# A change to a kernel

A Trainium2 kernel in raw Bass. Each change is traced through the code before it is run; then its result is given, and at the end why.

## The kernel

This version passes the check below. Parts that the changes do not touch are left out, as marked.

~~~python
import concourse.bass as bass
from concourse import mybir
from contextlib import ExitStack
F32 = mybir.dt.float32
F32R = mybir.dt.float32r
F16 = mybir.dt.float16
I32 = mybir.dt.int32
ALU = mybir.AluOpType
ACT = mybir.ActivationFunctionType
AX = mybir.AxisListType
P = 128
N = 1250
D = 1024
E = 20000
NT = -(-N // P)
NP = NT * P
TAIL = N - (NT - 1) * P
KD = D // P
HALF = 512
R = 8
# ... lines 21 to 24 left out
SB = 32
NS = NP // SB
CA = EC + NT
CH2 = CA // 2
WG = -(-NS // 3)
LQ = -(-((E + NP + NS * (P - 1)) // P) // 4)
LS = 4 * LQ
CW = NP // 4
# ... lines 33 to 35 left out
AL = 320
PUTS_A1 = 72
BF16 = mybir.dt.bfloat16
QT = 4
QE = QT * P
# ... lines 41 to 46 stand in the diff
class Phase(ExitStack):
    def __init__(self, nc):
        super().__init__()
        self.nc, self.sems = nc, []
        self.callback(self.clear)
    def sem(self, name):
        self.sems.append(self.nc.alloc_semaphore(name))
        return self.sems[-1]
# ... lines 55 to 57 left out
class Count:
    def __init__(self, sem):
        self.sem, self.n = sem, 0
# ... lines 61 to 64 left out
class LayerNormRelu:
    def __init__(self, ctx, nc, tag, ps, deep=2, bufs=None):
        def sem(name):
            return ctx.sem(f"{tag}_{name}")
        def sb(name, shape, dt):
            return ctx.enter_context(nc.sbuf_tensor(f"{tag}_{name}", shape, dt))
        self.nc, self.ps, self.deep = nc, ps, deep
        self.h, self.hi, self.lo = bufs if bufs is not None else (
            sb("h", [P, 2, D], F32), sb("hi", [P, 2, KD, P], F32R), sb("lo", [P, 2, KD, P], F32R))
# ... lines 74 to 76 left out
        self.lo_ready = sem("lo_ready")
        self.used = sem("used")
        self.h_read = sem("h_read")
    def turn(self, pe, ident, b):
        pe.wait_ge(self.h_ready, b + 1)
        for half in range(2):
            if b >= self.deep:
                pe.wait_ge(self.lo_ready, 2 * (b - self.deep) + half + 1)
# ... lines 85 to 88 left out
    def part_hi(self, act, b):
        for half in range(2):
            act.wait_ge(self.turned, 2 * b + half + 1)
            if b >= 2 and half == 0:
                act.wait_ge(self.used, b - 1)
            self.nc.scalar.activation(self.hi[:, b % 2, 4 * half:4 * half + 4, :].rearrange("p k n -> p (k n)"),
                                      self.ps[2 * (b % self.deep) + half][:, :], ACT.Copy).then_inc(self.hi_ready, 1)
    def part_lo(self, dve, b):
        for half in range(2):
            dve.wait_ge(self.hi_ready, 2 * b + half + 1)
            self.nc.vector.tensor_tensor(self.lo[:, b % 2, 4 * half:4 * half + 4, :].rearrange("p k n -> p (k n)"),
                                         self.ps[2 * (b % self.deep) + half][:, :],
                                         self.hi[:, b % 2, 4 * half:4 * half + 4, :].rearrange("p k n -> p (k n)").bitcast(F32),
                                         ALU.subtract).then_inc(self.lo_ready, 1)
    def product(self, pe, b, w_hi, w_lo, banks, width=D, w_ready=None, between=None):
# ... lines 104 to 118 left out
class Norm:
    def __init__(self, nc, sb):
        self.nc = nc
        self.parts, self.mv = sb("parts", [P, NT, 2, 6]), sb("mv", [P, NT, 2])
        self.var, self.std = sb("var", [P, NT]), sb("std", [P, NT])
        self.rstd, self.shift = sb("rstd", [P, NT]), sb("shift", [P, NT])
    def begin(self, ctx, tag):
        self.s_var, self.s_std = ctx.sem(tag + "_var"), ctx.sem(tag + "_std")
        self.s_rstd, self.s_ready = ctx.sem(tag + "_rstd"), ctx.sem(tag + "_norm_ready")
# ... lines 128 to 138 left out
    def part_var(self, cols):
        self.nc.vector.tensor_scalar_add(self.var[:, cols], self.mv[:, cols, 1], LN_EPS).then_inc(self.s_var, 1)
    def part_vector(self, dve, cols, i):
        dve.wait_ge(self.s_std, i + 1)
        self.nc.vector.reciprocal(self.rstd[:, cols], self.std[:, cols]).then_inc(self.s_rstd, 1)
        dve.wait_ge(self.s_rstd, i + 1)
        self.nc.vector.scalar_tensor_tensor(out=self.shift[:, cols], in0=self.mv[:, cols, 0], scalar=-1.0, in1=self.rstd[:, cols],
                                            op0=ALU.mult, op1=ALU.mult).then_inc(self.s_ready, 1)
    def part_scalar(self, act, cols, i):
        act.wait_ge(self.s_var, i + 1)
        self.nc.scalar.activation(self.std[:, cols], self.var[:, cols], ACT.Sqrt).then_inc(self.s_std, 1)
    def scalar(self, act):
        act.wait_ge(self.s_var, 1)
        self.nc.scalar.activation(self.std[:, :], self.var[:, :], ACT.Sqrt).then_inc(self.s_std, 1)
        act.wait_ge(self.s_ready, 1)
def act_h(nc, act, ln, X, s, b):
    if b >= 2:
        act.wait_ge(ln.turned, 2 * (b - 2) + 2)
    nc.scalar.activation(ln.h[:, b % 2, :], X[:, b, :], ACT.Relu, bias=s.shift[:, b:b + 1],
                         scale=s.rstd[:, b:b + 1]).then_inc(ln.h_ready, 1)
class Weights:
    def __init__(self, ctx, nc, tag, dram, width=D, slots=4, stage=None):
        def sem(name):
            return ctx.sem(f"{tag}_{name}")
        self.nc, self.dram, self.slots = nc, dram, slots
        self.stage = ctx.enter_context(nc.sbuf_tensor(f"{tag}_stage", [P, slots, width], F32)) if stage is None else stage
        self.hi = ctx.enter_context(nc.sbuf_tensor(f"{tag}_hi", [P, KD, width], F32R))
        self.lo = ctx.enter_context(nc.sbuf_tensor(f"{tag}_lo", [P, KD, width], F32R))
        self.loaded = [sem(f"loaded{i}") for i in range(slots)]
        self.hi_out = sem("hi_out")
        self.lo_out = sem("lo_out")
    def load(self, sp, ks=range(KD)):
        for k in ks:
            if k >= self.slots:
                sp.wait_ge(self.lo_out, k - self.slots + 1)
            sp.dma_start(self.stage[:, k % self.slots, :], self.dram[k * P:(k + 1) * P, :]).then_inc(self.loaded[k % self.slots], 16)
    def part_hi(self, act, k):
        act.wait_ge(self.loaded[k % self.slots], 16 * (k // self.slots + 1))
        self.nc.scalar.activation(self.hi[:, k, :], self.stage[:, k % self.slots, :], ACT.Copy).then_inc(self.hi_out, 1)
    def part_lo(self, dve, k):
        dve.wait_ge(self.hi_out, k + 1)
        self.nc.vector.tensor_tensor(self.lo[:, k, :], self.stage[:, k % self.slots, :], self.hi[:, k, :].bitcast(F32),
                                     ALU.subtract).then_inc(self.lo_out, 1)
def row_broadcast(dram_row, width):
    return dram_row.rearrange("(a n) -> a n", a=1).to_broadcast([P, width])
def nodes_phase(nc, a, t, cst, X, ps, keep, st):
    with Phase(nc) as ctx:
        def sb(name, shape, dt=F32):
            return ctx.enter_context(nc.sbuf_tensor("e_" + name, shape, dt))
        def sem(name):
            return ctx.sem("e_" + name)
        ident, tri, along16 = cst["ident"], cst["tri"], cst["along16"]
        ln = LayerNormRelu(ctx, nc, "n0", ps, deep=1)
# ... lines 192 to 209 left out
        prod, acc = sb("prod", [P, 3 * CA]), sb("acc", [P, 3 * CA])
# ... lines 211 to 213 left out
        many, tiles, tiles16 = sb("many", [P, 1]), sb("tiles", [P, 1]), sb("tiles16", [P, 1], F16)
        base16, first = sb("base16", [P, NS], F16), sb("first", [P, 1])
# ... lines 216 to 220 left out
        RING = 6
# ... lines 222 to 233 left out
        s_w, s_edges, s_rms = sem("w_in"), sem("edges_in"), sem("rms_in")
# ... lines 235 to 240 left out
        s_tab = [sem(f"tab{i}") for i in range(XB)]
        s_chain = sem("v_chain")
# ... lines 243 to 247 left out
        s_spot, s_put, s_listed, s_ones = sem("spots_ready"), sem("puts_ready"), sem("listed"), sem("ones_set")
# ... lines 249 to 251 left out
        GROUPS = [range(g, min(g + 4, CA)) for g in range(0, CA, 4)]
# ... lines 253 to 371 left out
                nc.vector.tensor_scalar(keep["last"][:, :], ps[1][:, 65:65 + NS], -1.0, None, ALU.add)
# ... lines 373 to 629 left out
def softmax_phase(nc, a, t, cst, ps, keep):
    with Phase(nc) as ctx:
        def sb(name, shape, dt=F32):
            return ctx.enter_context(nc.sbuf_tensor("m_" + name, shape, dt))
        def sem(name):
            return ctx.sem("m_" + name)
# ... lines 636 to 638 left out
        NG, NX, NO, EARLY = 8, 4, 4, 16
# ... lines 640 to 653 left out
        s_chain = sem("v_chain")
# ... lines 655 to 710 left out
        def _(dve):
            chain = Count(s_chain)
# ... lines 713 to 722 left out
                nc.vector.tensor_tensor(oh[:, t0:t1, :], cst["along16"][:, 0:SB].unsqueeze(1).to_broadcast([P, t1 - t0, SB]),
                                        keep["dls16"][:, t0:t1].unsqueeze(2).to_broadcast([P, t1 - t0, SB]), ALU.is_equal).then_inc(s_oh, 1)
# ... lines 725 to 753 left out
            dve.wait_ge(s_eo, LQ)
            for c in range(HD):
                nc.vector.tensor_tensor_scan(hist[:, :, c], f[:, :], hist[:, :, c], 0.0, ALU.mult, ALU.add).then_inc(s_scan, 1)
            dve.wait_ge(s_scan, HD)
        @block.tensor
        def _(pe):
            def one_hots(n):
                pe.wait_ge(s_oh, 1 if 4 * n + 3 < EARLY else 2)
                if n >= 1:
                    pe.wait_ge(s_oht, n)
                for i in range(4):
                    last_ = nc.tensor.matmul(rep[i * SB:(i + 1) * SB, i * P:(i + 1) * P], oh[:, 4 * n + i, :], ident16[:, :], start=True, stop=True)
                last_.then_inc(s_rep, 1)
# ... lines 767 to 780 left out
            for i in range(LQ + 2):
# ... lines 782 to 803 left out
                if i < LQ:
                    pe.wait_ge(s_lg, i + 1)
                    if i >= 2:
                        pe.wait_ge(s_exp, i - 1)
# ... lines 808 to 814 stand in the diff
        def sem(name):
            return ctx.sem("u_" + name)
        ident, along16 = cst["ident"], cst["along16"]
        lsrc, bqs, dls, last, hist = keep["lsrc"], keep["bqs"], keep["dls"], keep["last"], keep["hist"]
        NR = 3
        tab = sb("tab", [P, NS, HD])
        den = sb("den", [P, NS])
        comb = sb("comb", [P, 2, H, P], F32R)
# ... lines 823 to 829 stand in the diff
        s_w, s_whi, s_wlo, s_tab, s_tab_g = sem("wu_in"), sem("wu_hi_out"), sem("wu_lo_out"), sem("tab_in"), sem("tab_in_g")
        s_norm, s_aT, s_hi, s_lo, s_up, s_xadd = sem("agg_normed"), sem("agg_turned"), sem("agg_hi"), sem("agg_lo"), sem("up_done"), sem("x_added")
        s_one, s_cmm, s_cout = sem("one_hots"), sem("counted"), sem("counts_copied")
        s_out = [sem(f"pairs_out{r}") for r in range(NR)]
# ... lines 834 to 854 stand in the diff
            for s in range(MINE, NS):
                n = nc.gpsimd.value_load(last[0:1, s:s + 1], min_val=0, max_val=LS - 1)
                pool.dma_start(tab[:, s, :], hist[:, bass.ds(n, 1), :].rearrange("p n d -> p (n d)")).then_inc(s_tab_g, 16)
        @block.scalar
# ... lines 859 to 865 stand in the diff
                    act.wait_ge(s_cmm, 4 * m + x + 1)
                    nc.scalar.activation(pairs[:, m % NR, x, :], ps[4 + x][:, 0:CW], ACT.Copy).then_inc(s_cout, 1)
                if m == FIRST - 4:
                    act.wait_ge(s_w, 32)
                    nc.scalar.activation(wu_hi[:, :, :], wu[:, :, :], ACT.Copy).then_inc(s_whi, 1)
                b = step_at(m)
                if 0 <= b < NT:
                    act.wait_ge(s_aT, b + 1)
# ... lines 874 to 879 stand in the diff
            def link(ins):
                chain.up(ins)
                dve.wait_ge(s_chain, chain.n)
            def one_hots(m):
                if m >= NR:
                    dve.wait_ge(s_cmm, 4 * (m - NR + 1))
# ... lines 886 to 893 stand in the diff
                    last_ = nc.vector.tensor_tensor(X[:, b, n * HALF:(n + 1) * HALF], X[:, b, n * HALF:(n + 1) * HALF], ps[2 + n][:, :], ALU.add)
                last_.then_inc(s_xadd, 1)
                dve.wait_ge(s_xadd, b + 1)
                st.tile(X, b, link)
            link(nc.vector.tensor_copy(srcf[:, :], lsrc[:, :]))
            link(nc.vector.tensor_scalar(quarter[:, :], srcf[:, :], float(CW), None, ALU.is_ge))
# ... lines 900 to 908 stand in the diff
                    nc.vector.tensor_copy(rowf[:, 0:1], row_i[:, :])
                    link(nc.vector.tensor_copy(lastf[:, :], last[:, :]))
                    link(nc.vector.tensor_scalar(rowf[:, 1:2], rowf[:, 0:1], float(LS // 2), None, ALU.add))
# ... lines 912 to 914 left out
                    nc.vector.tensor_copy(keep["sel"][:, :, 0], upto[:, :, 0])
                    link(nc.vector.tensor_tensor(keep["sel"][:, :, 1:NS], upto[:, :, 1:NS], upto[:, :, 0:NS - 1], ALU.subtract))
                if m == FIRST - 3:
                    dve.wait_ge(s_tab, 16 * MINE)
                    dve.wait_ge(s_tab_g, 16 * (NS - MINE))
                    link(nc.vector.tensor_scalar(den[:, :], tab[:, :, DH], 1e-16, None, ALU.add))
                    link(nc.vector.reciprocal(den[:, :], den[:, :]))
                    for g in range(NT // 2):
                        cut = slice(8 * g, 8 * g + 8)
                        nc.vector.tensor_tensor(tab[:, cut, 0:DH], tab[:, cut, 0:DH], den[:, cut].unsqueeze(2).to_broadcast([P, 8, DH]), ALU.mult).then_inc(s_norm, 1)
                    dve.wait_ge(s_whi, 1)
                    nc.vector.tensor_tensor(wu_lo[0:DH, :, :], wu[0:DH, :, :], wu_hi[0:DH, :, :].bitcast(F32), ALU.subtract).then_inc(s_wlo, 1)
                k = step_at(m)
                if 0 <= k - 1 < NT:
                    b = k - 1
                    dve.wait_ge(s_hi, b + 1)
                    nc.vector.tensor_tensor(comb[DH:P, b % 2, :, :].rearrange("p h (s d) -> p h s d", d=SB), ps[b % 2][DH:P, :].rearrange("p (s h d) -> p h s d", h=H, d=SB),
# ... lines 932 to 937 stand in the diff
                pe.wait_ge(s_norm, b // 2 + 1)
                if b >= 2:
                    pe.wait_ge(s_lo, b - 1)
# ... lines 941 to 944 left out
            def up(b):
                if b == 0:
                    pe.wait_ge(s_wlo, 1)
# ... lines 948 to 950 left out
                for h in range(H):
                    for n in range(2):
                        nc.tensor.matmul(ps[2 + n][:, :], comb[:, b % 2, h, :], wu_hi[:, h, n * HALF:(n + 1) * HALF], start=(h == 0), stop=False)
# ... lines 954 to 962 stand in the diff
                k = step_at(m)
                if 0 <= k < NT:
# ... lines 965 to 1125 stand in the diff
                                in_=keep["rec"][0:EP, c, :], in_offset=None).then_inc(done, 16)
    pool.wait_ge(done, 16 * len(columns))
def neighbour_phase(nc, a, t, cst, X, ps, st, h1, al, ar, dinv, keep):
    with Phase(nc) as ctx:
        def sb(name, shape, dt=F32):
            return ctx.enter_context(nc.sbuf_tensor("q_" + name, shape, dt))
        def sem(name):
            return ctx.sem("q_" + name)
# ... lines 1134 to 1149 left out
        s_off, s_whole, s_deg, s_root = sem("self_off"), sem("counts_copied"), sem("deg_done"), sem("deg_root")
        s_row, s_rowout = sem("al_turned"), sem("al_row_out")
        s_chain, s_u, s_ex, s_pr = sem("v_chain"), sem("u_ready"), sem("ex_ready"), sem("p_ready")
        s_phi, s_plo, s_hhi, s_hlo = sem("p_hi_out"), sem("p_lo_out"), sem("h1_hi_out"), sem("h1_lo_out")
        s_agg, s_neg, s_en, s_x, s_out = sem("agg_done"), sem("neg_ready"), sem("exp_ready"), sem("x_ready"), sem("x_out")
        s_bank, s_listed = sem("banks_read"), sem("listed")
        block = ctx.enter_context(nc.Block())
        @block.sync
        def _(sp):
            def counts_in(b):
                cols = t["counts"].rearrange("(k p) n -> p k n", p=P)[:, :, b * P:(b + 1) * P]
                sp.dma_start(p[:, b % CB, :, :], cols).then_inc(s_p[b % CB], 16)
            for b in range(CB):
                counts_in(b)
            for b in range(NT):
# ... lines 1165 to 1167 left out
                if b >= 2:
                    sp.wait_ge(s_x, b - 1)
                    sp.dma_start(t["x2"][(b - 2) * P:(b - 1) * P, :], X[:, b - 2, :]).then_inc(s_out, 16)
            for b in range(NT - 2, NT):
                sp.wait_ge(s_x, b + 1)
                sp.dma_start(t["x2"][b * P:(b + 1) * P, :], X[:, b, :]).then_inc(s_out, 16)
            sp.wait_ge(s_out, 16 * NT)
# ... lines 1175 to 1217 left out
        def _(dve):
            chain = Count(s_chain)
# ... lines 1220 to 1316 left out
def relations_phase(nc, a, t, cst, X, ps, st, keep):
    with Phase(nc) as ctx:
        def sb(name, shape, dt=F32):
            return ctx.enter_context(nc.sbuf_tensor("r_" + name, shape, dt))
        def sem(name):
            return ctx.sem("r_" + name)
        ident, along, bq = cst["ident"], cst["along"], keep["bq"]
# ... lines 1324 to 1327 left out
        WS, YB, GB, CB, HB = 4, 3, 2 * QT, 2, 6
        weight, root, gate = a["L2_gnn_weight"], a["L2_gnn_root"], a["L2_gnn_w_gate"]
# ... lines 1330 to 1334 left out
        FIRST = [R * NT + 3, 2 * R * NT + 3]
# ... lines 1336 to 1339 left out
        stage = sb("stage", [P, WS, HALF])
        w_hi, w_lo = sb("w_hi", [P, KD, HALF], F32R), sb("w_lo", [P, KD, HALF], F32R)
# ... lines 1342 to 1353 left out
        s_w, s_whi, s_wlo, s_wfree = [sem(f"w_in{i}") for i in range(WS)], sem("w_hi_out"), sem("w_lo_out"), sem("w_used")
        s_prod, s_yev, s_dev, s_yout = sem("products"), sem("y_copied"), sem("u_or_z_read"), [sem(f"y_out{i}") for i in range(YB)]
        s_meta, s_split, s_bias, s_u0 = sem("list_in"), sem("list_split"), sem("gate_bias_in"), sem("bias_in")
        s_chain = sem("v_chain")
        s_oh, s_cmm, s_cadd = sem("one_hots"), sem("counted"), sem("counts_added")
# ... lines 1359 to 1435 left out
            def w_part(n):
                act.wait_ge(s_w[n % WS], 16 * (n // WS + 1))
                if n >= KD:
                    act.wait_ge(s_wfree, n - KD + 1)
                nc.scalar.activation(w_hi[:, n % KD, :], stage[:, n % WS, :], ACT.Copy).then_inc(s_whi, 1)
# ... lines 1441 to 1494 left out
            def w_part(n):
                dve.wait_ge(s_whi, n + 1)
                nc.vector.tensor_tensor(w_lo[:, n % KD, :], stage[:, n % WS, :], w_hi[:, n % KD, :].bitcast(F32), ALU.subtract).then_inc(s_wlo, 1)
            def one_hots(i, u):
                cols = slice(i * QT, (i + 1) * QT)
                nc.vector.tensor_tensor(oht[:, u, :].rearrange("p (t r) -> p t r", r=R), along[:, 0:R].unsqueeze(1).to_broadcast([P, QT, R]),
                                        meta[:, cols, 2].unsqueeze(2).to_broadcast([P, QT, R]), ALU.is_equal)
                return nc.vector.tensor_tensor(oh[:, u, :].rearrange("p (t d) -> p t d", d=P), along[:, :].unsqueeze(1).to_broadcast([P, QT, P]),
                                               dl[:, cols].unsqueeze(2).to_broadcast([P, QT, P]), ALU.is_equal)
            def count(i):
                if i >= CB:
                    dve.wait_ge(s_cmm, i - CB + 1)
                one_hots(i, i % CB).then_inc(s_oh, 1)
# ... lines 1508 to 1671 left out
def tail_phase(nc, a, t, cst, X, x_at, ps, st, dinv, out):
    with Phase(nc) as ctx:
        def sb(name, shape, dt=F32):
            return ctx.enter_context(nc.sbuf_tensor("z_" + name, shape, dt))
        def at_next():
            return -(-nc.sbuf_base // 32) * 32
        def placed(name, shape, dt, offset):
            return nc.alloc_sbuf_tensor_at("z_" + name, shape, dt, offset=offset)
        def sem(name):
            return ctx.sem("z_" + name)
        ident = cst["ident"]
        st.begin(ctx, "l3s")
        stage = sb("stage", [P, 4, D])
        wa_hi, wa_lo = sb("wa_hi", [P, KD, HALF], F32R), sb("wa_lo", [P, KD, HALF], F32R)
        h = sb("h", [P, 2, D])
        hi, lo = sb("hi", [P, 2, KD, P], F32R), sb("lo", [P, 2, KD, P], F32R)
# ... lines 1688 to 1697 left out
        ln = LayerNormRelu(ctx, nc, "l3", ps, bufs=(h, hi, lo))
        arrived = [sem("in0"), sem("in1")]
        s_turn, s_hi, s_lo, s_mm, s_th, s_z, s_x, s_out = (sem(n) for n in (
            "turned", "hi_out", "lo_out", "product_done", "tanh_ready", "z_ready", "x_ready", "x3_out"))
        s_in, s_wturn, s_whi, s_wlo, s_bias = [sem(f"w_in{o}") for o in range(KD)], sem("w_turned"), sem("w_hi_out"), sem("w_lo_out"), sem("bias_in")
# ... lines 1703 to 1705 left out
        s_chain = sem("v_chain")
        EARLY, LATE = slice(0, 8), slice(8, NT)
# ... lines 1708 to 1770 left out
            def w_part(g):
                act.wait_ge(s_wturn, g + 1)
                nc.scalar.activation(group(g)[2], w_bank(g)[:, :].rearrange("p (k n) -> p k n", n=P), ACT.Copy).then_inc(s_whi, 1)
# ... lines 1774 to 1825 left out
            def w_part(g):
                dve.wait_ge(s_whi, g + 1)
                nc.vector.tensor_tensor(group(g)[3], w_bank(g)[:, :].rearrange("p (k n) -> p k n", n=P), group(g)[2].bitcast(F32), ALU.subtract).then_inc(s_wlo, 1)
# ... lines 1829 to 1914 left out
        def _(pe):
# ... lines 1916 to 1976 left out
            for b in range(1, NT):
# ... lines 1978 to 1981 left out
                for k in range(KD):
                    if k % 4 == 0:
                        pe.wait_ge(ln.lo_ready, 2 * b + k // 4 + 1)
                    half_step(b, k, 0)
                    last = half_step(b, k, 1)
                last.then_inc(ln.used, 1)
# ... lines 1988 to 1999 left out
def constants(nc, cst, t):
    with Phase(nc) as ctx:
# ... lines 2002 to 2010 left out
        def _(pool):
            nc.gpsimd.iota(pads[:, :, :], pattern=[[0, LT], [0, REC]], base=0, channel_multiplier=R).then_inc(s_pads, 1)
            nc.gpsimd.memset(cst["ident"][:, :], 0.0).then_inc(s_set, 1)
# ... lines 2014 to 2016 left out
            nc.gpsimd.memset(cst["tri"][:, :], 1.0).then_inc(s_set, 1)
# ... lines 2018 to 2025 left out
        def _(dve):
# ... lines 2027 to 2030 left out
            nc.vector.tensor_copy(cst["along"][:, :], along_i[:, :])
def gnn_kernel(nc, a, out, stop=None):
    t = {"xl": nc.dram_tensor("t_xl", [NP, XL], F32, kind="Internal").ap(),
# ... lines 2034 to 2039 stand in the diff
         "tiles": nc.dram_tensor("t_tiles", [LS, P * CW], F16, kind="Internal").ap()}
    for n in ("x2", "x3", "h2", "zx"):
        t[n] = nc.dram_tensor("t_" + n, [NP, D], F32, kind="Internal").ap()
    with Phase(nc) as ctx:
        def sb(name, shape, dt=F32):
            return ctx.enter_context(nc.sbuf_tensor(name, shape, dt))
        ps = [ctx.enter_context(nc.psum_tensor(f"bank{i}", [P, HALF], F32)) for i in range(8)]
        cst = {"ident": sb("ident", [P, P]), "tri": sb("tri", [P, CA], F16), "ident16": sb("ident16", [P, P], F16), "along": sb("along", [P, P]),
               "ones": sb("ones", [P, 2]), "ones16": sb("ones16", [P, 2], F16)}
        x_at = -(-nc.sbuf_base // 32) * 32
        X = sb("x", [P, NT, D])
        al, ar, dinv = sb("al", [P, NT]), sb("ar", [P, NT]), sb("dinv", [P, NT])
        constants(nc, cst, t)
        st = Norm(nc, sb)
# ... lines 2054 to 2059 stand in the diff
                keep["lsrc"], keep["bqs"] = listed("lsrc", [P, LS], I32), listed("bqs", [P, LS], I32)
                keep["rst"], keep["dls"], keep["att"] = listed("rst", [P, LS]), listed("dls", [P, LS]), listed("att", [P, HID])
                cst["unit"], cst["along16"] = listed("unit", [P, CA], F16), listed("along16", [P, AL], F16)
                keep["dls16"] = listed("dls16", [P, LS], F16)
                keep["oh"], keep["last"] = listed("oh", [P, LS, SB], F16), listed("last", [P, NS], I32)
# ... lines 2065 to 2073 stand in the diff
_INS = ["x", "src", "dst", "edge_type_8", "L0_gnn_rms_w", "L0_gnn_W_down", "L0_gnn_Wl", "L0_gnn_Wr", "L0_gnn_att", "L0_gnn_W_up",
        "L1_gnn_W", "L1_gnn_a", "L2_gnn_weight", "L2_gnn_root", "L2_gnn_bias", "L2_gnn_w_gate", "L2_gnn_b_gate", "L3_gnn_W", "L3_gnn_b"]
def kernel(**inputs):
    import numpy as _np
# ... lines 2078 to 2090 left out
~~~

## The check

Each version is built for the chip and then run in the instruction-level simulator with its race detector on. The run must end, and the outputs must be finite and agree with the reference within bounds. A version can fail by a data race, a semaphore race, a deadlock, NaN or inf, wrong values, a read of memory that it has not written, or a refusal by the build. The simulator fills memory that was never written with NaN and refuses most reads of bytes that still belong to an earlier tile. The race detector takes semaphore waits and drains, with what follows from them, as order. Queue order serves between TensorE's matmuls and transposes, except in the row-tile case below; on another engine it does not order a compute instruction's write after an earlier compute instruction's read, whatever the distance. It also counts as data races, when nothing orders them, two engines on one PSUM bank and 32-partition quadrant, reads included; two matmuls from different row tiles of one tiling mode into one bank and quadrant; and two Pool instructions in which different Q7 cores both read or both write the same 16 partitions, the cores being counted from each operand's start partition. A wait on an engine's compute instruction covers its earlier compute instructions. Most reads of SBUF or PSUM bytes last written under another tensor's name are refused, padding included.

## Change 1, to the kernel above

~~~diff
--- before.py
+++ after.py
@@ -41,6 +41,8 @@
 NQ = (E + NT * (QE - 1)) // QE
 LT = NQ * QT
 CC = EC // 2
+PRE = 5
+M1 = 30
 REC = 3
 XB = 4
 LN_EPS = 1e-5
@@ -808,7 +810,7 @@
                     for x in range(4):
                         last_ = nc.tensor.transpose(vb[i % 2][:, x * P:(x + 1) * P], spread[:, i % 2, x, :, :].rearrange("p h d -> p (h d)"), ident[:, :])
                     last_.then_inc(s_v, 1)
-def up_phase(nc, a, t, cst, X, ps, keep, st):
+def up_phase(nc, a, t, cst, X, ps, keep, st, stage_at):
     with Phase(nc) as ctx:
         def sb(name, shape, dt=F32):
             return ctx.enter_context(nc.sbuf_tensor("u_" + name, shape, dt))
@@ -823,7 +825,7 @@
         wu, wu_hi, wu_lo = sb("wu", [P, H, D]), sb("wu_hi", [P, H, D], F32R), sb("wu_lo", [P, H, D], F32R)
         srcf, part = sb("srcf", [P, LS]), sb("part", [P, LS])
         quarter = sb("quarter", [P, LS])
-        col16, row16 = sb("col16", [P, LS], F16), sb("row16", [P, LS], F16)
+        col, row16 = sb("col", [P, LS]), sb("row16", [P, LS], F16)
         one_r, one_c = sb("one_r", [P, NR, 4, P], F16), sb("one_c", [P, NR, 4, CW], F16)
         pairs = sb("pairs", [P, NR, 4, CW], F16)
         lastf, row_i, rowf, upto = sb("lastf", [P, NS]), sb("row_i", [P, 1], I32), sb("rowf", [P, 2]), sb("upto", [P, 2, NS])
@@ -834,21 +836,36 @@
         s_chain, s_iota = sem("v_chain"), sem("iota")
         block = ctx.enter_context(nc.Block())
         FIRST = 16
-        STEPS = [FIRST + 11 * k // 4 for k in range(NT + 3)]
+        STEPS = [FIRST + k for k in range(NT + 3)]
         MINE = 12
-        assert STEPS[-1] < LQ
+        EARLY = slice(0, 8)
+        assert STEPS[-1] < M1
+        stage = keep["stage"] = nc.alloc_sbuf_tensor_at("stage", [P, PRE, D], F32, offset=stage_at)
+        st.begin(ctx, "us")
+        s_cols, s_kept, s_stage = sem("columns_ready"), sem("lists_out"), sem("w_in")
         def step_at(m):
             return STEPS.index(m) if m in STEPS else -1
         @block.sync
         def _(sp):
-            for m in range(LQ):
+            sp.wait_ge(s_cols, 1)
+            sp.dma_start(t["cols"], col[:, :]).then_inc(s_kept, 16)
+            sp.dma_start(t["rows"], row16[:, :]).then_inc(s_kept, 16)
+            sp.dma_start(t["along"], along16[:, :]).then_inc(s_kept, 16)
+            for m in range(M1):
                 if m < MINE:
                     n = nc.sync.value_load(last[0:1, m:m + 1], min_val=0, max_val=LS - 1)
                     sp.dma_start(tab[:, m, :], hist[:, bass.ds(n, 1), :].rearrange("p n d -> p (n d)")).then_inc(s_tab, 16)
                 sp.wait_ge(s_cout, 4 * m + 4)
                 sp.dma_start(t["tiles"][4 * m:4 * m + 4, :].rearrange("x (p c) -> p x c", c=CW), pairs[:, m % NR, :, :]).then_inc(s_out[m % NR], 16)
+                if m == FIRST:
+                    sp.wait_ge(s_tab, 16 * MINE)
+                    sp.wait_ge(s_tab_g, 16 * (NS - MINE))
+                    for k in range(PRE):
+                        sp.dma_start(stage[:, k, :], a["L1_gnn_W"][k * P:(k + 1) * P, :]).then_inc(s_stage, 16)
             for r in range(NR):
-                sp.wait_ge(s_out[r], 16 * len(range(r, LQ, NR)))
+                sp.wait_ge(s_out[r], 16 * len(range(r, M1, NR)))
+            sp.wait_ge(s_kept, 48)
+            sp.wait_ge(s_stage, 16 * PRE)
         @block.gpsimd
         def _(pool):
             nc.gpsimd.iota(row_i[:, :], pattern=[[1, 1]], base=0, channel_multiplier=1).then_inc(s_iota, 1)
@@ -859,7 +876,7 @@
         def _(act):
             for x in range(2):
                 act.dma_start(wu[x * DH:(x + 1) * DH, :, :], a["L0_gnn_W_up"].rearrange("(h j) n -> j h n", j=DH)).then_inc(s_w, 16)
-            for m in range(LQ):
+            for m in range(M1):
                 if m >= NR:
                     act.wait_ge(s_out[m % NR], 16 * (m // NR))
                 for x in range(4):
@@ -874,6 +891,7 @@
                     if b >= 2:
                         act.wait_ge(s_up, b - 1)
                     nc.scalar.activation(comb[:, b % 2, :, :].rearrange("p h (s d) -> p h s d", d=SB), ps[b % 2][:, :].rearrange("p (s h d) -> p h s d", h=H, d=SB), ACT.Copy).then_inc(s_hi, 1)
+            st.part_scalar(act, EARLY, 0)
         @block.vector
         def _(dve):
             chain = Count(s_chain)
@@ -886,8 +904,8 @@
                 cut = slice(4 * m, 4 * m + 4)
                 nc.vector.tensor_tensor(one_r[:, m % NR, :, :], along16[:, 0:P].unsqueeze(1).to_broadcast([P, 4, P]),
                                         row16[:, cut].unsqueeze(2).to_broadcast([P, 4, P]), ALU.is_equal)
-                nc.vector.tensor_tensor(one_c[:, m % NR, :, :], along16[:, 0:CW].unsqueeze(1).to_broadcast([P, 4, CW]),
-                                        col16[:, cut].unsqueeze(2).to_broadcast([P, 4, CW]), ALU.is_equal).then_inc(s_one, 1)
+                for x in range(4):
+                    nc.vector.tensor_scalar(one_c[:, m % NR, x, :], along16[:, 0:CW], col[:, 4 * m + x:4 * m + x + 1], None, ALU.is_equal).then_inc(s_one, 1)
             def up_add(b):
                 dve.wait_ge(s_up, b + 1)
                 for n in range(2):
@@ -900,9 +918,10 @@
             for q in range(2, 4):
                 link(nc.vector.tensor_scalar(part[:, :], srcf[:, :], float(q * CW), None, ALU.is_ge))
                 link(nc.vector.tensor_tensor(quarter[:, :], quarter[:, :], part[:, :], ALU.add))
-            nc.vector.scalar_tensor_tensor(out=col16[:, :], in0=quarter[:, :], scalar=-float(CW), in1=srcf[:, :], op0=ALU.mult, op1=ALU.add)
+            nc.vector.scalar_tensor_tensor(out=col[:, :], in0=quarter[:, :], scalar=-float(CW), in1=srcf[:, :], op0=ALU.mult, op1=ALU.add)
             link(nc.vector.scalar_tensor_tensor(out=row16[:, :], in0=quarter[:, :], scalar=float(SB), in1=dls[:, :], op0=ALU.mult, op1=ALU.add))
-            for m in range(LQ):
+            nc.vector.sem_inc(s_cols, 1)
+            for m in range(M1):
                 one_hots(m)
                 if m == 2:
                     dve.wait_ge(s_iota, 1)
@@ -932,6 +951,9 @@
                                             comb[DH:P, b % 2, :, :].rearrange("p h (s d) -> p h s d", d=SB).bitcast(F32), ALU.subtract).then_inc(s_lo, 1)
                 if 0 <= k - 3 < NT:
                     up_add(k - 3)
+                if k - 3 == EARLY.stop - 1:
+                    st.part_var(EARLY)
+            st.part_vector(dve, EARLY, 0)
         @block.tensor
         def _(pe):
             def turn(b):
@@ -954,9 +976,9 @@
                     for n in range(2):
                         last_ = nc.tensor.matmul(ps[2 + n][:, :], comb[0:DH, b % 2, h, :], wu_lo[0:DH, h, n * HALF:(n + 1) * HALF], start=False, stop=(h == H - 1))
                 last_.then_inc(s_up, 1)
-            for m in range(LQ):
-                pe.wait_ge(s_one, m + 1)
+            for m in range(M1):
                 for x in range(4):
+                    pe.wait_ge(s_one, 4 * m + x + 1)
                     if m >= 1:
                         pe.wait_ge(s_cout, 4 * (m - 1) + x + 1)
                     nc.tensor.matmul(ps[4 + x][:, 0:CW], one_r[:, m % NR, x, :], one_c[:, m % NR, x, :], start=True, stop=True).then_inc(s_cmm, 1)
@@ -965,161 +987,215 @@
                     turn(k)
                 if 0 <= k - 2 < NT:
                     up(k - 2)
-def product_phase(nc, a, t, cst, X, ps, st, tag, weight, finish, keep, new_norm=True):
+def attention_phase(nc, a, t, cst, X, ps, st, h1, al, ar, keep, stage_at):
     with Phase(nc) as ctx:
-        ln = LayerNormRelu(ctx, nc, tag, ps, deep=1)
-        if new_norm:
-            st.begin(ctx, tag + "s")
-        w = Weights(ctx, nc, tag + "w", weight, slots=2)
-        done = ctx.sem(tag + "_read")
-        f = finish(ctx, ln, done)
+        def sb(name, shape, dt=F32):
+            return ctx.enter_context(nc.sbuf_tensor("a_" + name, shape, dt))
+        def sem(name):
+            return ctx.sem("a_" + name)
+        def placed(name, shape, dt, offset):
+            return nc.alloc_sbuf_tensor_at("a_" + name, shape, dt, offset=stage_at + offset)
+        a_row = a["L1_gnn_a"].rearrange("a n -> (a n)")
+        assert -(-nc.sbuf_base // 32) * 32 == stage_at
+        sb("room", [P, PRE, D])
+        stage = keep["stage"]
+        NR = 3
+        one_r, one_c = placed("one_r", [P, NR, 4, P], F16, 0), placed("one_c", [P, NR, 4, CW], F16, NR * 8 * P)
+        pairs = placed("pairs", [P, NR, 4, CW], F16, NR * 8 * (P + CW))
+        HN, WIDE = LS // 2, 2 * CW
+        c_in, c_out = placed("c_in", [P, 3, 2, WIDE], F16, 0), placed("c_out", [P, 2, WIDE], F32, 12 * WIDE)
+        ln = LayerNormRelu(ctx, nc, "a1", ps, deep=1)
+        st.begin(ctx, "a1s")
+        w_hi, w_lo = sb("w_hi", [P, KD, D], F32R), sb("w_lo", [P, KD, D], F32R)
+        vec, prod = sb("vec", [P, 2 * D]), sb("prod", [P, D])
+        col, row16, along16 = sb("col", [P, LS]), sb("row16", [P, LS], F16), sb("along16", [P, AL], F16)
+        s_w, s_whi, s_wlo = [sem(f"w_in{k}") for k in range(PRE, KD)], sem("w_hi_out"), sem("w_lo_out")
+        s_vec, s_chain, s_listed, done = sem("vec_in"), sem("v_chain"), sem("listed"), sem("read")
+        s_lists, s_one, s_cmm, s_cout = sem("lists_in"), sem("one_hots"), sem("counted"), sem("counts_copied")
+        s_out = [sem(f"pairs_out{r}") for r in range(NR)]
+        s_cin = [sem(f"tiles_in{r}") for r in range(3)]
+        s_sum, s_cev, s_sumout = sem("tiles_summed"), sem("sums_copied"), [sem(f"counts_out{r}") for r in range(2)]
+        LATE = slice(8, NT)
         sel = keep["sel"]
-        CHUNKS, HN, WIDE = P // 2, LS // 2, 2 * CW
-        CUTS = [(0, CW), (CW, CW)]
-        GROUPS = [(c, j) for c in range(CHUNKS) for j in range(len(CUTS))]
-        c_in = ctx.enter_context(nc.sbuf_tensor(tag + "_c_in", [P, 3, 2, WIDE], F16))
-        c_out = ctx.enter_context(nc.sbuf_tensor(tag + "_c_out", [P, 2, WIDE], F32))
-        s_cin = [ctx.sem(f"{tag}_tiles_in{r}") for r in range(3)]
-        s_sum, s_cev, s_cout = ctx.sem(tag + "_tiles_summed"), ctx.sem(tag + "_sums_copied"), [ctx.sem(f"{tag}_counts_out{r}") for r in range(2)]
+        COUNTS = [(m, x) for m in range(M1, LQ) for x in range(4)]
+        CHUNKS = P // 2
+        SUMS = [(c, j) for c in range(CHUNKS) for j in range(2)]
+        GAPS = 3 * KD
+        C_END, S_AT, S_END = 4 * GAPS + 12, 4 * GAPS + 18, (NT - 1) * GAPS - 3
+        def spread_over(n, first, end):
+            at = {}
+            for i in range(n):
+                at.setdefault(first + i * (end - first) // n, []).append(i)
+            return at
+        counts_at, sums_at = spread_over(len(COUNTS), 0, C_END), spread_over(len(SUMS), S_AT, S_END)
+        def within(at, b):
+            return [i for g in range((b - 1) * GAPS, b * GAPS) for i in at.get(g, [])] if b >= 1 else []
+        def quads_for(b):
+            first = {COUNTS[i][0]: g for g in counts_at for i in counts_at[g] if COUNTS[i][1] == 0}
+            return [m for m in range(M1, LQ) if (b - 1) * GAPS + GAPS // 2 <= first[m] < b * GAPS + GAPS // 2]
         block = ctx.enter_context(nc.Block())
-        def groups_of(b):
-            return range(len(GROUPS) * (b - 1) // (NT - 1), len(GROUPS) * b // (NT - 1)) if b >= 1 else range(0)
         @block.sync
         def _(sp):
-            f.sync(sp)
-            w.load(sp)
+            sp.dma_start(col[:, :], t["cols"]).then_inc(s_lists, 16)
+            sp.dma_start(row16[:, :], t["rows"]).then_inc(s_lists, 16)
+            sp.dma_start(along16[:, :], t["along"]).then_inc(s_lists, 16)
+            for k in range(PRE, KD):
+                sp.wait_ge(s_wlo, k - PRE + 1)
+                sp.dma_start(stage[:, k - PRE, :], a["L1_gnn_W"][k * P:(k + 1) * P, :]).then_inc(s_w[k - PRE], 16)
+            sp.dma_start(vec[:, :], row_broadcast(a_row, 2 * D)).then_inc(s_vec, 16)
+            for i in range(LQ - M1):
+                sp.wait_ge(s_cout, 4 * i + 4)
+                sp.dma_start(t["tiles"][4 * (M1 + i):4 * (M1 + i) + 4, :].rearrange("x (p c) -> p x c", c=CW), pairs[:, i % NR, :, :]).then_inc(s_out[i % NR], 16)
+            for r in range(NR):
+                sp.wait_ge(s_out[r], 16 * len(range(r, LQ - M1, NR)))
+            sp.wait_ge(s_cmm, len(COUNTS))
             for c in range(CHUNKS + 2):
                 if c < CHUNKS:
                     if c >= 3:
-                        sp.wait_ge(s_sum, len(CUTS) * (c - 2))
+                        sp.wait_ge(s_sum, 2 * (c - 2))
                     for x in range(2):
                         sp.dma_start(c_in[0:HN, c % 3, x, :], t["tiles"][x * HN:(x + 1) * HN, c * WIDE:(c + 1) * WIDE]).then_inc(s_cin[c % 3], 16)
                 if c >= 2:
                     e = c - 2
                     q, d0 = e // 16, 2 * (e % 16)
-                    sp.wait_ge(s_cev, len(CUTS) * (e + 1))
+                    sp.wait_ge(s_cev, 2 * (e + 1))
                     sp.dma_start(t["counts"].rearrange("(s d) n -> s d n", d=SB)[:, d0:d0 + 2, q * CW:(q + 1) * CW],
-                                 c_out[0:NS, e % 2, :].rearrange("s (d n) -> s d n", d=2)).then_inc(s_cout[e % 2], 16)
+                                 c_out[0:NS, e % 2, :].rearrange("s (d n) -> s d n", d=2)).then_inc(s_sumout[e % 2], 16)
             for r in range(2):
-                sp.wait_ge(s_cout[r], 16 * (CHUNKS // 2))
+                sp.wait_ge(s_sumout[r], 16 * (CHUNKS // 2))
         @block.gpsimd
         def _(pool):
-            f.gpsimd(pool)
+            list_puts(nc, pool, t, keep, s_listed, range(PUTS_A1))
         @block.scalar
         def _(act):
-            if new_norm:
-                st.scalar(act)
-            f.before_h(act, 0)
+            def w_part(k):
+                if k >= PRE:
+                    act.wait_ge(s_w[k - PRE], 16)
+                nc.scalar.activation(w_hi[:, k, :], stage[:, k % PRE, :], ACT.Copy).then_inc(s_whi, 1)
+            def count_out(i):
+                m, x = COUNTS[i]
+                q = m - M1
+                act.wait_ge(s_cmm, i + 1)
+                if i == 0:
+                    act.wait_ge(s_wlo, KD)
+                if q >= NR and x == 0:
+                    act.wait_ge(s_out[q % NR], 16 * (q // NR))
+                nc.scalar.activation(pairs[:, q % NR, x, :], ps[2 + i % 2][:, 0:CW], ACT.Copy).then_inc(s_cout, 1)
+            def sum_out(g):
+                c, j = SUMS[g]
+                act.wait_ge(s_sum, g + 1)
+                if c >= 2 and j == 0:
+                    act.wait_ge(s_sumout[c % 2], 16 * (c // 2))
+                nc.scalar.activation(c_out[0:NS, c % 2, j * CW:(j + 1) * CW], ps[2 + g % 2][0:NS, 0:CW], ACT.Copy).then_inc(s_cev, 1)
             act_h(nc, act, ln, X, st, 0)
-            for b in range(NT + 1):
+            w_part(0)
+            ln.part_hi(act, 0)
+            for k in range(1, 3):
+                w_part(k)
+            act_h(nc, act, ln, X, st, 1)
+            for k in range(3, KD):
+                w_part(k)
+            for b in range(1, NT + 1):
+                if b + 1 == LATE.start:
+                    st.part_scalar(act, LATE, 0)
+                    act.wait_ge(st.s_ready, 1)
                 if b + 1 < NT:
-                    f.before_h(act, b + 1)
                     act_h(nc, act, ln, X, st, b + 1)
                 if b < NT:
-                    if b == 0:
-                        for k in range(KD):
-                            w.part_hi(act, k)
-                            if k == 1:
-                                ln.part_hi(act, b)
-                    else:
-                        ln.part_hi(act, b)
-                for g in groups_of(b - 1):
-                    c, j = GROUPS[g]
-                    c0, n = CUTS[j]
-                    act.wait_ge(s_sum, g + 1)
-                    if c >= 2 and j == 0:
-                        act.wait_ge(s_cout[c % 2], 16 * (c // 2))
-                    nc.scalar.activation(c_out[0:NS, c % 2, c0:c0 + n], ps[2 + g % 2][0:NS, 0:n], ACT.Copy).then_inc(s_cev, 1)
-                if b >= 1:
-                    f.scalar(act, b - 1)
+                    ln.part_hi(act, b)
+                for i in within(counts_at, b - 1):
+                    count_out(i)
+                for g in within(sums_at, b - 1):
+                    sum_out(g)
+                act.wait_ge(ln.used, b)
+                for n in range(2):
+                    last = nc.scalar.activation(h1[:, b - 1, n * HALF:(n + 1) * HALF], ps[4 + 2 * ((b - 1) % 2) + n][:, :], ACT.Copy)
+                last.then_inc(done, 1)
         @block.vector
         def _(dve):
-            if new_norm:
-                st.vector(dve)
-            for b in range(NT + 1):
+            def w_part(k):
+                dve.wait_ge(s_whi, k + 1)
+                nc.vector.tensor_tensor(w_lo[:, k, :], stage[:, k % PRE, :], w_hi[:, k, :].bitcast(F32), ALU.subtract).then_inc(s_wlo, 1)
+            def one_hots(m):
+                q = m - M1
+                if q == 0:
+                    dve.wait_ge(s_wlo, KD)
+                    dve.wait_ge(s_lists, 48)
+                if q >= NR:
+                    dve.wait_ge(s_cmm, 4 * (q - NR + 1))
+                nc.vector.tensor_tensor(one_r[:, q % NR, :, :], along16[:, 0:P].unsqueeze(1).to_broadcast([P, 4, P]),
+                                        row16[:, 4 * m:4 * m + 4].unsqueeze(2).to_broadcast([P, 4, P]), ALU.is_equal)
+                for x in range(4):
+                    nc.vector.tensor_scalar(one_c[:, q % NR, x, :], along16[:, 0:CW], col[:, 4 * m + x:4 * m + x + 1], None, ALU.is_equal).then_inc(s_one, 1)
+            def ends(b):
                 if b == 0:
-                    for k in range(KD):
-                        w.part_lo(dve, k)
-                        if k == 1:
-                            ln.part_lo(dve, b)
-                elif b < NT:
+                    dve.wait_ge(s_vec, 16)
+                dve.wait_ge(done, b + 1)
+                for j, out in enumerate((al, ar)):
+                    if 2 * b + j > 0:
+                        dve.wait_ge(s_chain, 2 * b + j)
+                    nc.vector.tensor_tensor_reduce(out=prod[:, :], in0=h1[:, b, :], in1=vec[:, j * D:(j + 1) * D], scale=1.0, scalar=0.0,
+                                                   op0=ALU.mult, op1=ALU.add, accum_out=out[:, b:b + 1]).then_inc(s_chain, 1)
+            st.part_var(LATE)
+            w_part(0)
+            ln.part_lo(dve, 0)
+            for k in range(1, KD):
+                w_part(k)
+            for m in quads_for(0):
+                one_hots(m)
+            for b in range(1, NT + 1):
+                if b == 7:
+                    st.part_vector(dve, LATE, 0)
+                if b < NT:
                     ln.part_lo(dve, b)
-                if b >= 1:
-                    f.vector(dve, b - 1)
-            f.vector_end(dve)
+                for m in quads_for(b):
+                    one_hots(m)
+                ends(b - 1)
+            dve.wait_ge(s_chain, 2 * NT)
         @block.tensor
         def _(pe):
+            def count(i):
+                m, x = COUNTS[i]
+                pe.wait_ge(s_one, i + 1)
+                if i >= 2:
+                    pe.wait_ge(s_cout, i - 1)
+                nc.tensor.matmul(ps[2 + i % 2][:, 0:CW], one_r[:, (m - M1) % NR, x, :], one_c[:, (m - M1) % NR, x, :], start=True, stop=True).then_inc(s_cmm, 1)
             def sum_of_tiles(g):
-                c, j = GROUPS[g]
-                c0, n = CUTS[j]
+                c, j = SUMS[g]
+                if g < 2:
+                    pe.wait_ge(s_cout, len(COUNTS) - 1 + g)
                 if j == 0:
                     pe.wait_ge(s_cin[c % 3], 32 * (c // 3 + 1))
                 if g >= 2:
                     pe.wait_ge(s_cev, g - 1)
                 for x in range(2):
-                    last = nc.tensor.matmul(ps[2 + g % 2][0:NS, 0:n], sel[0:HN, x, :], c_in[0:HN, c % 3, x, c0:c0 + n], start=(x == 0), stop=(x == 1))
+                    last = nc.tensor.matmul(ps[2 + g % 2][0:NS, 0:CW], sel[0:HN, x, :], c_in[0:HN, c % 3, x, j * CW:(j + 1) * CW], start=(x == 0), stop=(x == 1))
                 last.then_inc(s_sum, 1)
-            def sums(b, k):
-                todo = groups_of(b)
-                for g in todo[len(todo) * max(k - 1, 0) // 6:len(todo) * max(k, 0) // 6]:
-                    sum_of_tiles(g)
             ln.turn(pe, cst["ident"][:, :], 0)
             for b in range(NT):
                 if b + 1 < NT:
                     ln.turn(pe, cst["ident"][:, :], b + 1)
                 if b >= 2:
                     pe.wait_ge(done, b - 1)
-                ln.product(pe, b, w.hi, w.lo, [ps[4 + 2 * (b % 2)], ps[5 + 2 * (b % 2)]], w_ready=w.lo_out, between=sums)
-class Finish:
-    def __init__(self, nc, ctx, ln, done, ps, X):
-        self.nc, self.ln, self.done, self.ps, self.X = nc, ln, done, ps, X
-        self.make(ctx)
-    def make(self, ctx):
-        pass
-    def bank(self, b, n):
-        return self.ps[4 + 2 * (b % 2) + n]
-    def sync(self, sp):
-        pass
-    def gpsimd(self, pool):
-        pass
-    def before_h(self, act, b):
-        pass
-    def scalar(self, act, b):
-        pass
-    def vector(self, dve, b):
-        pass
-    def vector_end(self, dve):
-        pass
-def attention_phase(nc, a, t, cst, X, ps, st, h1, al, ar, keep):
-    a_row = a["L1_gnn_a"].rearrange("a n -> (a n)")
-    class F(Finish):
-        def make(self, ctx):
-            def sem(name):
-                return ctx.sem("a_" + name)
-            self.vec = ctx.enter_context(nc.sbuf_tensor("a_vec", [P, 2 * D], F32))
-            self.prod = ctx.enter_context(nc.sbuf_tensor("a_prod", [P, D], F32))
-            self.vec_in, self.chain, self.listed = sem("vec_in"), sem("v_chain"), sem("listed")
-        def gpsimd(self, pool):
-            list_puts(nc, pool, t, keep, self.listed, range(PUTS_A1))
-        def sync(self, sp):
-            sp.dma_start(self.vec[:, :], row_broadcast(a_row, 2 * D)).then_inc(self.vec_in, 16)
-        def scalar(self, act, b):
-            act.wait_ge(self.ln.used, b + 1)
-            for n in range(2):
-                last = nc.scalar.activation(h1[:, b, n * HALF:(n + 1) * HALF], self.bank(b, n)[:, :], ACT.Copy)
-            last.then_inc(self.done, 1)
-        def vector(self, dve, b):
-            if b == 0:
-                dve.wait_ge(self.vec_in, 16)
-            dve.wait_ge(self.done, b + 1)
-            for j, out in enumerate((al, ar)):
-                if 2 * b + j > 0:
-                    dve.wait_ge(self.chain, 2 * b + j)
-                nc.vector.tensor_tensor_reduce(out=self.prod[:, :], in0=h1[:, b, :], in1=self.vec[:, j * D:(j + 1) * D], scale=1.0, scalar=0.0,
-                                               op0=ALU.mult, op1=ALU.add, accum_out=out[:, b:b + 1]).then_inc(self.chain, 1)
-        def vector_end(self, dve):
-            dve.wait_ge(self.chain, 2 * NT)
-    product_phase(nc, a, t, cst, X, ps, st, "a1", a["L1_gnn_W"], lambda ctx, ln, done: F(nc, ctx, ln, done, ps, X), keep)
+                for k in range(KD):
+                    if k % 4 == 0:
+                        pe.wait_ge(ln.lo_ready, 2 * b + k // 4 + 1)
+                    if b == 0:
+                        pe.wait_ge(s_wlo, k + 1)
+                    for j, (x_, w_, first, end) in enumerate(((ln.hi, w_hi, k == 0, False), (ln.hi, w_lo, False, False), (ln.lo, w_hi, False, k == KD - 1))):
+                        for n in range(2):
+                            last = nc.tensor.matmul(ps[4 + 2 * (b % 2) + n][:, :], x_[:, b % 2, k, :], w_[:, k, n * HALF:(n + 1) * HALF], start=first, stop=end)
+                        if b >= 1 and not end:
+                            for i in counts_at.get((b - 1) * GAPS + 3 * k + j, []):
+                                count(i)
+                            for g in sums_at.get((b - 1) * GAPS + 3 * k + j, []):
+                                sum_of_tiles(g)
+                last.then_inc(ln.used, 1)
+                if b >= 1:
+                    for i in counts_at.get(b * GAPS - 1, []):
+                        count(i)
+                    for g in sums_at.get(b * GAPS - 1, []):
+                        sum_of_tiles(g)
 def list_puts(nc, pool, t, keep, done, columns):
     for c in columns:
         pool.indirect_dma_start(out=t["list"][:, :], out_offset=bass.IndirectOffsetOnAxis(ap=keep["cell"][0:EP, c:c + 1], axis=0),
@@ -2034,6 +2110,9 @@
          "xr": nc.dram_tensor("t_xr", [NP, 2 * HID], F32, kind="Internal").ap(),
          "list": nc.dram_tensor("t_list", [LT * P, REC], I32, kind="Internal").ap(),
          "inv": nc.dram_tensor("t_inv", [NP * R, 1], F32, kind="Internal").ap(),
+         "cols": nc.dram_tensor("t_cols", [P, LS], F32, kind="Internal").ap(),
+         "rows": nc.dram_tensor("t_rows", [P, LS], F16, kind="Internal").ap(),
+         "along": nc.dram_tensor("t_along", [P, AL], F16, kind="Internal").ap(),
          "y0": nc.dram_tensor("t_y0", [NP * R, HALF], F32, kind="Internal").ap(),
          "y1": nc.dram_tensor("t_y1", [NP * R, HALF], F32, kind="Internal").ap(),
          "counts": nc.dram_tensor("t_counts", [NP, NP], F32, kind="Internal").ap(),
@@ -2054,6 +2133,7 @@
         keep = {"bq": sb("bq", [P, NQ], I32), "sel": sb("sel", [P, 2, NS], F16)}
         with nc.sbuf_tensor("rec", [P, EC, REC], I32) as rec, nc.sbuf_tensor("cell", [P, EC], I32) as cell:
             keep["rec"], keep["cell"] = rec, cell
+            stage_at = -(-nc.sbuf_base // 32) * 32 + 4 * NT * D
             with ExitStack() as lists:
                 def listed(name, shape, dt=F32):
                     return lists.enter_context(nc.sbuf_tensor(name, shape, dt))
@@ -2065,9 +2145,9 @@
                 nodes_phase(nc, a, t, cst, X, ps, keep, st)
                 keep["hist"] = listed("hist", [P, LS, HD])
                 softmax_phase(nc, a, t, cst, ps, keep)
-                up_phase(nc, a, t, cst, X, ps, keep, st)
+                up_phase(nc, a, t, cst, X, ps, keep, st, stage_at)
             with nc.sbuf_tensor("h1", [P, NT, D], F32) as h1:
-                attention_phase(nc, a, t, cst, X, ps, st, h1, al, ar, keep)
+                attention_phase(nc, a, t, cst, X, ps, st, h1, al, ar, keep, stage_at)
             neighbour_phase(nc, a, t, cst, X, ps, st, h1, al, ar, dinv, keep)
         relations_phase(nc, a, t, cst, X, ps, st, keep)
         tail_phase(nc, a, t, cst, X, x_at, ps, st, dinv, out)
~~~

### Trace

1. Hunks in order.
 - Constants: PRE = 5, M1 = 30.
 - `up_phase`: gains `stage_at`. `col16` (F16) becomes `col` (F32). STEPS become 16..28. `stage` is placed at a fixed offset. Semaphores `s_cols`, `s_kept`, `s_stage` are new. The loops run to M1, and `one_c` is made in four `tensor_scalar` calls. The norm of tiles 0..7 moves here.
 - `product_phase` and `Finish` are replaced by a written-out `attention_phase`, with quads 30..51 of the counts, the sums, W in five slots, and `one_r`, `one_c`, `pairs`, `c_in`, `c_out` laid over the stage. Banks 2 and 3 serve counts, then sums.
 - DRAM `cols`, `rows`, `along` are new, and the kernel computes `stage_at`.

2. Sizes. NT = 10, NP = 1280, NS = 40. 20000 + 1280 + 40·127 = 26360, which gives 206 columns, so LQ = 52, LS = 208, CW = 320. STEPS[-1] = 28 < 30, so the assert holds. COUNTS has (52−30)·4 = 88 entries.

3. Is `col` ready for its readers? Its write is followed by `link(...row16...)`. The DVE waits on that later instruction, and the wait covers the earlier one. `nc.vector.sem_inc(s_cols, 1)` follows that wait, so the DMA of `col` and the first `one_hots` are ordered. `s_one` rises by 4 per quad and PE waits `4 * m + x + 1`, which matches.

4. Do adjacent STEPS block `up_phase`? At step k, PE runs `turn(k)` and `up(k-2)`. `up(k-2)` needs lo(k−2), made by DVE at step k−1. DVE's `up_add(k-3)` needs `up(k-3)`, run by PE at step k−1. ACT's hi(k) needs `turn(k)` and up(k−2), both of PE step k, and PE does not need hi(k) within that step. No cycle shows in the printed lines.

5. Does `stage` overwrite live data in `up_phase`? It lies 40960 to 61440 bytes past the list base. The lists before `hist` come to about 19 KB (EC and HID are not printed; 160 and 256 are taken), so the overlap is with `hist`. The `hist` reads printed here are the `tab` DMAs, and sp waits `s_tab` 192 and `s_tab_g` 16·28 before loading. These loads are ordered, and `wait_ge(s_stage, 16 * PRE)` ends them. In attention, `h1` takes 40960 bytes, so the assert on `stage_at` agrees. The bytes are read under the same handle.

6. Norm of the early tiles. `part_var(EARLY)` comes at k = 10, after the linked `st.tile` of tile 7. The last shift write has no wait in the phase, and attention's ACT reads it first. `constants` also ends with a DVE copy to `along` that carries no increment, so the code relies on the block's end for such order. The block's own exit is not printed.

7. Overlays in attention. `one_r` is 3072 bytes at 0, `one_c` 7680 at 3072, `pairs` 7680 at 10752; the end is 18432, below 20480. DVE and ACT first write them after `s_wlo` reaches 8. `c_in` is loaded after sp waits every `s_out` and `s_cmm` 88. `c_out` follows `s_sum`, which follows `s_cin`. All ordered.

8. Space in attention, with EC = 160: constants 1696, X 40960, al/ar/dinv 192, norm 832, bq and sel 384, rec and cell 2560, h1 40960, room 20480, ln 24576, weights 131072/2 = 65536, vec and prod 12288, col/row16/along16 1888. The sum is 212352. The Trainium skill's SBUF page leaves about 208 KiB = 212992. It fits narrowly.

9. Count schedule. Count i sits at slot `i * 108 // 88`. PE runs slots 24(b−1) to 24b−1 during product(b). DVE makes `quads_for(b)`, those whose first slot is in [24b−12, 24b+12), in its iteration b, between `part_lo(b)` and `ends(b-1)`. Quad q ≥ 3 waits `s_cmm` ≥ 4(q−2), that is, all of quad q−3 counted. Can that quad lie in product(b+1), which needs DVE's next iteration?

10. First trips. b = 0: quads 0, 1, 2 at slots 0, 4, 9, with no reuse wait. b = 1: quads 3..7 at 14, 19, 24, 29, 34. Quad 7 waits for count 19, at 19·108//88 = 23. That slot runs right after product(1), before `turn(3)`. It passes with nothing to spare. ACT serves those counts in its iteration 2, after `part_hi(2)`, whose turn precedes product(1).

11. b = 2: quads 8..12 at 39, 44, 49, 54, 58. Quad 12 waits for count 39, at 4212//88 = 47, the last slot of product(2). This passes as well.

12. b = 3: the range is [60, 84). Quads 13..17 start at 63, 68, 73, 78, 83 (68·108//88 = 7344//88 = 83). For quad 17 (m = 47) `dve.wait_ge(s_cmm, 4 * (q - NR + 1))` asks for 60, so count 59 must be complete. Its slot is 59·108//88 = 6372//88 = 72, which belongs to product(4), at k = 0, j = 0.

13. What does PE need to reach slot 72? After product(3), with 59 counts issued, PE enters b = 4 and calls `turn(5)`. With deep = 1 that waits `lo_ready` ≥ 2·4+0+1 = 9. Product(4) itself waits `lo_ready` ≥ 9 too. DVE has made `part_lo(0)` to `part_lo(3)`, which gives 8. `part_lo(4)` is in DVE iteration 4, behind the stalled `one_hots(47)`. PE thus waits for DVE at 9, and DVE waits for PE at `s_cmm` 60 while it stands at 59.

14. Can anything else raise either semaphore? The only `s_cmm` increments are in `count`, called in slot order on PE's queue. The only `lo_ready` increments are in `part_lo` on DVE, also in program order. ACT and sp then stop behind them. No timing avoids it.

15. Remaining places. The LATE norm at b = 7 pairs ACT's `part_scalar` with DVE's `part_vector` without a cycle, and the sums span slots 114..212 after the counts. Neither is reached.

16. Weighing. The cycle of steps 12 and 13 follows from fixed integers and occurs on every schedule. The narrow space sum and the unprinted block exit are only possible faults. The forecast is a hang in attention, with PE at `turn(5)` and DVE at the one-hots of quad 47.

Verdict before the run: it deadlocks (chance of passing: 4 in 100).

### Result

The version deadlocked.

~~~text
DeadlockException: Deadlock detected!
simulate(): machine quiescent with 26 timeline(s) still parked — deadlock:
  core 0 I-12909: parked on SemWait { wait: SyncWait { sync_type: semaphore, id: 122, ant_name: Some("a_counts_copied"), wait_mode: sem_ge_imm, wait_value: Some(60), wait_reg: None }, receive_overhead_ns: 0 }
  core 0 I-13658: parked on SemWait { wait: SyncWait { sync_type: semaphore, id: 101, ant_name: Some("a1_turned"), wait_mode: sem_ge_imm, wait_value: Some(11), wait_reg: None }, receive_overhead_ns: 4 }
  core 0 I-14239: parked on SemWait { wait: SyncWait { sync_type: semaphore, id: 121, ant_name: Some("a_counted"), wait_mode: sem_ge_imm, wait_value: Some(60), wait_reg: None }, receive_overhead_ns: 7 }
  core 0 I-14779: parked on SemWait { wait: SyncWait { sync_type: semaphore, id: 103, ant_name: Some("a1_lo_ready"), wait_mode: sem_ge_imm, wait_value: Some(9), wait_reg: None }, receive_overhead_ns: 29 }
[cut]
~~~

## Trying a fix

Steps 12 and 13 found this: the DVE is parked on `a_counted` 60, PE on `a1_lo_ready` 9. ACT on `a1_turned` 11 and sp on `a_counts_copied` 60 follow. A repair can move quad 17's one-hots behind `part_lo(4)`: the window in `quads_for` reaches one slot too far.

~~~diff
--- before.py
+++ after.py
@@ -1033,5 +1033,5 @@
         def quads_for(b):
             first = {COUNTS[i][0]: g for g in counts_at for i in counts_at[g] if COUNTS[i][1] == 0}
-            return [m for m in range(M1, LQ) if (b - 1) * GAPS + GAPS // 2 <= first[m] < b * GAPS + GAPS // 2]
+            return [m for m in range(M1, LQ) if (b - 1) * GAPS + GAPS // 2 - 1 <= first[m] < b * GAPS + GAPS // 2 - 1]
         block = ctx.enter_context(nc.Block())
         @block.sync
~~~

The lead becomes 11 slots. A quad's awaited count lies 9·108/88, just over 11 slots, before its first count, so it now always falls below slot 24b. Quad 17, at slot 83, moves to iteration 4, still in time for product(4); the last window [83, 107) holds quads 17 to 21, and quad 21 waits for slot 92. No space or count changes. The sums and the unprinted phase exits from attention on remain unproven by the first run. Chance of passing: 80 in 100.

The patched version passed the check.

The run confirms the cure: quad 17 is now made in iteration 4, behind `part_lo(4)`, and the sums and phase exits that the forecast left open pass the check too; the version was not run on a chip. No wait is added or loosened. Given up is one slot of lead: quad 17's one-hots come one iteration later. No other printed place needs the same mend.

## Why change 1 failed

The rule comes from the code: a wait is never met if the increments that it needs can come only after it, whether they stand behind it on its own queue or, as here, behind another engine's wait for something queued behind it. Before the change no such ring crossed the product loop: all counts were made in `up_phase`, and the vector block of `product_phase` waited on no count. A chip would hang too (not run); the Trainium skill's page on debugging hangs lists unsatisfiable semaphore waits as a cause.

The trace in hindsight. The forecast before the first run was right, and steps 12 and 13 decided it; step 14's remark that ACT and sp stop behind the cycle is borne out by the other two lines of the message. Recounted, one figure is false: step 2 gives 206 columns, but the inner `// P` in `LQ` rounds 26360 / 128 down to 205. `LQ` is 52 either way, so nothing after it changes.

Step 5 rested on the unprinted EC and HID, taken as 160 and 256, and step 8 on the same EC. The space doubt of step 8 is settled in so far as the version built and ran. Step 6 left open the block's exit, which is not printed. The patched version keeps those lines, so the check accepts them, which settles nothing about the chip.

To carry over. When one engine prepares ring slots ahead of another from a computed schedule, find for each reuse wait the slot of the increment it needs. That slot must come before any wait of the consumer that depends, directly or through another engine, on work the preparing engine does only behind that reuse wait.
